# A change to a kernel

A Trainium2 kernel in Tile for eight cores. Each change is traced through the code before it is run; then its result is given, and at the end why.

## The inputs

From the reference program:

~~~python
kernel_name = 'mk_xattn_seq_d1_seqx_r8_237627'
_drawn_inputs = setup_float32
def setup_float32(seed: int=0):
    np.random.seed(seed)
    _w = jnp.asarray
    def _rec_inputs():
        import jax
        import jax.numpy as jnp
        _rk = jax.random.key(0)
        x = -0.0002928 + 1 * jax.random.normal(jax.random.fold_in(_rk, 1), (64, 64, 256), jnp.float32)
        _lenS = 64 - jax.random.randint(jax.random.fold_in(_rk, 7), (64,), 0, max(1, 64 // 4) + 1, jnp.int32)
        _lenS2 = 64 - jax.random.randint(jax.random.fold_in(_rk, 8), (64,), 0, max(1, 64 // 4) + 1, jnp.int32)
        _ctx_2048P = jax.random.normal(jax.random.fold_in(_rk, 11), (64, 16, 256), jnp.float32)
        _ctx_2048c = jax.random.dirichlet(jax.random.fold_in(_rk, 511), 0.3 * jnp.ones((16,), jnp.float32), (64, 64))
        _ctx_2048t = jnp.einsum('bsk,bkd->bsd', _ctx_2048c, _ctx_2048P)
        _ctx_2048t = _ctx_2048t * jax.lax.rsqrt(jnp.mean(jnp.square(_ctx_2048t)) + 1e-12) * 0.953939
        ctx_2048 = -1.39393e-06 + 0.999914 * (_ctx_2048t + 0.3 * jax.random.normal(jax.random.fold_in(_rk, 611), (64, 64, 256), jnp.float32))
        return (x, ctx_2048)
    x, ctx_2048 = _rec_inputs()
    def _L0_xattn_setup():
        import jax, jax.numpy as jnp
        import numpy as np
        N, C, S, S2, H, CTX = (4, 64, 256, 256, 8, 64)
        EPS = 1e-05
        key = jax.random.key(0)
        ks = jax.random.split(key, 6)
        sd = lambda fan: 1.0 / np.sqrt(fan)
        return {'input': jax.random.normal(ks[0], (N, C, S), jnp.float32), 'context': jax.random.normal(ks[1], (N, CTX, S2), jnp.float32), 'gamma': jnp.ones((C,), jnp.float32), 'beta': jnp.zeros((C,), jnp.float32), 'Wq': jax.random.normal(ks[2], (C * H, C), jnp.float32) * sd(C), 'bq': jnp.zeros((C * H,), jnp.float32), 'Wkv': jax.random.normal(ks[3], (C * H * 2, CTX), jnp.float32) * sd(CTX), 'bkv': jnp.zeros((C * H * 2,), jnp.float32), 'Wo': jax.random.normal(ks[4], (C, C * H), jnp.float32) * sd(C * H), 'bo': jnp.zeros((C,), jnp.float32)}
    _L0_xattn_all = _L0_xattn_setup()
    _L0_xattn_in = {k: v for k, v in _L0_xattn_all.items() if k in ('gamma', 'beta', 'Wq', 'bq', 'Wkv', 'bkv', 'Wo', 'bo')}
    del _L0_xattn_all
    return {'x': x, 'ctx_2048': ctx_2048, 'L0_xattn_gamma': _L0_xattn_in['gamma'], 'L0_xattn_beta': _L0_xattn_in['beta'], 'L0_xattn_Wq': _L0_xattn_in['Wq'], 'L0_xattn_bq': _L0_xattn_in['bq'], 'L0_xattn_Wkv': _L0_xattn_in['Wkv'], 'L0_xattn_bkv': _L0_xattn_in['bkv'], 'L0_xattn_Wo': _L0_xattn_in['Wo'], 'L0_xattn_bo': _L0_xattn_in['bo']}
def setup_float32(seed=0):
    import zlib
    import numpy as np
    out = dict(_drawn_inputs(seed))
    spreads = {'L0_xattn_gamma': (1.0, 0.2),
     'L0_xattn_beta': (0.0, 0.1),
     'L0_xattn_bq': (0.0, 0.1),
     'L0_xattn_bkv': (0.0, 0.1),
     'L0_xattn_bo': (0.0, 0.1)}
    factors = {}
    for name, (base, spread) in spreads.items():
        noise = np.random.default_rng([zlib.crc32(name.encode()), seed]).standard_normal(out[name].shape)
        drawn = base * np.exp(spread * noise) if base else spread * noise
        out[name] = jnp.asarray(drawn.astype(out[name].dtype))
    for name, factor in factors.items():
        out[name] = (out[name] * factor).astype(out[name].dtype)
    return out
def setup_inputs():
    return {k: jnp.asarray(v).astype(jnp.bfloat16) for k, v in setup_float32(0).items()}
~~~

## The kernel

This version passes the check below.

~~~python
from contextlib import ExitStack
from concourse import bass, mybir
from concourse.replica_groups import get_cc_xor_peer_info
BF16 = mybir.dt.bfloat16
F32 = mybir.dt.float32
ALU = mybir.AluOpType
ACTF = mybir.ActivationFunctionType
ENG = mybir.EngineType
CORES = ("core_a", "core_b", "hbm")
LOW, HIGH = 1e-24, 1e24
def input_shard_spec():
    return {"x": (CORES, None, None), "ctx_2048": (CORES, None, None)}
def col2(v):
    a = v[:]
    return bass.AP(tensor=a.tensor, offset=a.offset, ap=[[0, 2], [1, 64], [1, 1]])
def kernel(tc, ins, outs):
    nc = tc.nc
    x, ctx = ins["x"], ins["ctx_2048"]
    gamma, beta = ins["L0_xattn_gamma"], ins["L0_xattn_beta"]
    wq, bq = ins["L0_xattn_Wq"], ins["L0_xattn_bq"]
    wkv, bkv = ins["L0_xattn_Wkv"], ins["L0_xattn_bkv"]
    wo, bo = ins["L0_xattn_Wo"], ins["L0_xattn_bo"]
    out = outs[0]
    with ExitStack() as es:
        const = es.enter_context(tc.sbuf_pool(name="const", bufs=1))
        work = es.enter_context(tc.sbuf_pool(name="work", bufs=3))
        ps_s = es.enter_context(tc.psum_pool(name="ps_s", bufs=2))
        ps_z = es.enter_context(tc.psum_pool(name="ps_z", bufs=1))
        es.enter_context(tc.manual_schedule(engines={ENG.PE, ENG.DVE, ENG.Activation, ENG.SP, ENG.Pool}))
        x_sb = const.tile([128, 4, 256], BF16, name="x_sb")
        nc.sync.dma_start(out=x_sb[:, 0, :], in_=x[0:2].rearrange("t c s -> (t c) s"))
        wq_sb = const.tile([128, 4, 64], BF16, name="wq_sb")
        nc.sync.dma_start(out=wq_sb[:], in_=wq[:, :].rearrange("(h p) c -> p h c", p=128))
        wk_sb = const.tile([128, 4, 64], BF16, name="wk_sb")
        nc.sync.dma_start(out=wk_sb[:], in_=wkv[0:512, :].rearrange("(h p) c -> p h c", p=128))
        gb_sb = const.tile([128, 1], BF16, name="gb_sb")
        nc.sync.dma_start(out=gb_sb[:, 0:1], in_=col2(gamma))
        nc.sync.dma_start(out=x_sb[:, 1:4, :], in_=x[2:8].rearrange("(j t) c s -> (t c) j s", t=2))
        wo_sb = const.tile([64, 512], BF16, name="wo_sb")
        nc.sync.dma_start(out=wo_sb[:], in_=wo[:, :])
        wv_sb = const.tile([128, 4, 64], BF16, name="wv_sb")
        nc.sync.dma_start(out=wv_sb[:], in_=wkv[512:1024, :].rearrange("(h p) c -> p h c", p=128))
        bv_sb = const.tile([128, 4], BF16, name="bv_sb")
        nc.sync.dma_start(out=bv_sb[:], in_=bkv[512:1024].rearrange("(h p) -> p h", p=128))
        ctxd = const.tile([128, 8, 256], BF16, name="ctxd")
        for dup in range(2):
            nc.sync.dma_start(out=ctxd[64 * dup : 64 * dup + 64, 0:2], in_=ctx[0:2].rearrange("b d s -> d b s"))
        bo_sb = const.tile([128, 1], BF16, name="bo_sb")
        nc.sync.dma_start(out=bo_sb[:], in_=col2(bo))
        for dup in range(2):
            nc.sync.dma_start(out=ctxd[64 * dup : 64 * dup + 64, 2:8], in_=ctx[2:8].rearrange("b d s -> d b s"))
        bq_sb = const.tile([128, 4], BF16, name="bq_sb")
        beta_sb = const.tile([128, 64], BF16, name="beta_sb")
        nc.gpsimd.dma_start(out=beta_sb[:], in_=bass.AP(tensor=beta[:].tensor, offset=beta[:].offset, ap=[[0, 128], [1, 64]]))
        nc.gpsimd.dma_start(out=bq_sb[:], in_=bq[:].rearrange("(h p) -> p h", p=128))
        one = const.tile([128, 1], F32, name="one")
        nc.vector.memset(one[:, 0:1], 1.0)
        half = const.tile([128, 3], F32, name="half")
        nc.gpsimd.memset(half[:], -0.5)
        junk = const.tile([128, 256], BF16, name="junk")
        nc.scalar.activation(out=junk[:, 0:1], in_=one[:, 0:1], func=ACTF.Exp)
        warm = const.tile([128, 512], BF16, name="warm")
        nc.vector.memset(warm[:], 1.0)
        blk = const.tile([128, 2, 128], F32, name="blk")
        nc.vector.memset(blk[:, 0, :], 1.0 / 16384)
        mask = const.tile([128, 2, 1], F32, name="mask")
        nc.vector.memset(mask[:], 0.0)
        nc.vector.memset(mask[0:64, 0, :], 1.0)
        nc.vector.memset(mask[64:128, 1, :], 1.0)
        nc.vector.memset(blk[:, 1, :], 0.0)
        nc.vector.memset(blk[0:64, 1, 0:64], 1.0 / 16384)
        nc.vector.memset(blk[64:128, 1, 64:128], 1.0 / 16384)
        a_sb = [const.tile([128, 2, 2, 128], BF16, name=f"a_sb{hq}") for hq in range(2)]
        nc.gpsimd.memset(a_sb[0][:], 0.0)
        nc.gpsimd.memset(a_sb[1][:], 0.0)
        ident = const.tile([128, 128], BF16, name="ident")
        nc.gpsimd.memset(ident[:], 1.0)
        nc.gpsimd.affine_select(
            out=ident[:], in_=ident[:], pattern=[[-1, 128]], compare_op=ALU.is_equal,
            fill=0.0, base=0, channel_multiplier=1,
        )
        ctxT = const.tile([128, 8, 2, 65], BF16, name="ctxT")
        nc.gpsimd.memset(ctxT[:, :, :, 64:65], 1.0)
        w_ps = ps_s.tile([128, 2, 512], F32, name="s_ps")
        small = w_ps[:, 1, 0:32]
        early = ExitStack()
        ps_e = early.enter_context(tc.psum_pool(name="ps_e", bufs=1))
        bank = [ps_e.tile([128, 512], F32, name=f"bank{i}") for i in range(2)]
        a_ps = [ps_z.tile([128, 2, 512], F32, name="z_ps"), ps_s.tile([128, 2, 512], F32, name="s_ps")]
        def spin(n, w=512, dst=bank[1]):
            for _ in range(n):
                nc.tensor.matmul(dst[:, 0:w], lhsT=warm[:, 0:128], rhs=warm[:, 0:w], start=True, stop=True)
        st = const.tile([128, 4, 2], F32, name="st")
        stm = const.tile([128, 2, 2], F32, name="stm")
        sm = const.tile([128, 5, 2], F32, name="sm")
        m2 = const.tile([128, 5], F32, name="m2")
        nv = const.tile([128, 5], F32, name="nv")
        rs = const.tile([128, 5], F32, name="rs")
        nm = const.tile([128, 5], F32, name="nm")
        gbf = const.tile([128, 2], F32, name="gbf")
        qb_t = const.tile([128, 4, 64], F32, name="qb_t")
        qb_f = const.tile([128, 4], F32, name="qb_f")
        qb_b = const.tile([128, 4], BF16, name="qb_b")
        gs = [[const.tile([128, 2, 2, 256], BF16, name=f"g{j}_{hq}") for hq in range(2)] for j in range(4)]
        nb = const.tile([128, 2, 4], F32, name="nb")
        us = const.tile([128, 8], F32, name="us")
        xsw = const.tile([128, 256], BF16, name="xsw")
        xn = const.tile([128, 4, 256], BF16, name="xn")
        woT = const.tile([128, 4, 64], BF16, name="woT")
        junk2 = const.tile([128, 256], BF16, name="junk2")
        def square(j):
            nc.scalar.activation(out=junk[:], in_=x_sb[:, j, :], func=ACTF.Square, accum_out=st[:, j, 1:2])
        def total(j):
            nc.vector.tensor_scalar(
                out=junk2[:], in0=x_sb[:, j, :], scalar1=1.0, scalar2=0.0, op0=ALU.mult, op1=ALU.add, accum_out=st[:, j, 0:1],
            )
        def fold(hp):
            for par in range(2):
                r = slice(64 * par, 64 * par + 64)
                for t in range(2):
                    nc.tensor.matmul(
                        a_ps[hp // 2][64 * t : 64 * t + 64, par, 64 * (hp % 2) : 64 * (hp % 2) + 64],
                        lhsT=wq_sb[r, hp, :], rhs=wk_sb[r, hp, :], start=True, stop=True,
                    )
        def fold_out(hq, t, eng):
            r = slice(64 * t, 64 * t + 64)
            dst = a_sb[hq][r, t].rearrange("p h (a d) -> p a h d", a=2)
            src = a_ps[hq][r, :, 0:128].rearrange("p a (h d) -> p a h d", h=2)
            if eng is nc.scalar:
                nc.scalar.activation(out=dst, in_=src, func=ACTF.Identity, scale=gbf[r, 0:1])
            else:
                nc.vector.tensor_scalar(out=dst, in0=src, scalar1=gbf[r, 0:1], scalar2=None, op0=ALU.mult)
        def colsum(hq):
            for hi in range(2):
                c = 16 + 2 * hq + hi
                nc.tensor.matmul(small[:, c : c + 1], lhsT=a_sb[hq][:, 0, hi, :], rhs=warm[:, 0:1], start=True, stop=True)
        def first(t, hq, dst):
            for hi in range(2):
                nc.tensor.matmul(dst[:, 256 * hi : 256 * hi + 256], lhsT=a_sb[hq][:, t, hi, :], rhs=x_sb[:, 0, :], start=True, stop=True)
        def first_out(t, hq, src):
            nc.vector.scalar_tensor_tensor(
                out=gs[0][hq][:, t], in0=src.rearrange("p (h q) -> p h q", h=2), scalar=rs[:, t : t + 1],
                in1=nb[:, t, 2 * hq : 2 * hq + 2].unsqueeze(2).to_broadcast([128, 2, 256]), op0=ALU.mult, op1=ALU.add,
            )
        def moments(c, src):
            nc.vector.tensor_copy(out=sm[:, c, :], in_=src.rearrange("p (i k) -> p i k", k=2))
            yield
            nc.vector.tensor_tensor(out=m2[:, c], in0=sm[:, c, 0], in1=sm[:, c, 0], op=ALU.mult)
            yield
            nc.vector.tensor_tensor(out=nv[:, c], in0=sm[:, c, 1], in1=m2[:, c], op=ALU.subtract)
            yield
            nc.vector.tensor_scalar(out=nv[:, c], in0=nv[:, c], scalar1=0.0, scalar2=1e-5, op0=ALU.max, op1=ALU.add)
            yield
        def context(b0, b1, c_ps):
            n = 2 * (b1 - b0)
            c_ps = c_ps[:, 0 : 64 * n].rearrange("p (i d) -> p i d", d=64)
            for i in range(n):
                b, kt = b0 + i // 2, i % 2
                nc.tensor.transpose(c_ps[:, i, :], ctxd[64:128, b, 128 * kt : 128 * kt + 128], ident[64:128, 64:128])
            yield
            nc.vector.tensor_copy(out=ctxT[:, b0:b1, :, 0:64], in_=c_ps.rearrange("p (b k) d -> p b k d", k=2))
            yield
        def rsqrt(a, b):
            nc.gpsimd.tensor_tensor(out=rs[:, a:b], in0=nv[:, a:b], in1=half[:, 0 : b - a], op=ALU.pow)
        spin(5)
        square(0)
        total(0)
        nc.gpsimd.tensor_tensor(out=qb_t[:], in0=wq_sb[:], in1=beta_sb[:].unsqueeze(1).to_broadcast([128, 4, 64]), op=ALU.mult)
        nc.vector.tensor_tensor(
            out=stm[:], in0=st[:, 0:1, :].to_broadcast([128, 2, 2]), in1=mask[:].to_broadcast([128, 2, 2]), op=ALU.mult,
        )
        nc.tensor.matmul(small[:, 0:4], lhsT=blk[:, 0, :], rhs=stm[:].rearrange("p a b -> p (a b)"), start=True, stop=True)
        spin(1, 256)
        m = moments(slice(0, 2), small[:, 0:4])
        next(m)
        nc.vector.tensor_copy(out=gbf[:, 0:1], in_=gb_sb[:, 0:1])
        next(m)
        nc.vector.tensor_reduce(out=qb_f[:], in_=qb_t[:], op=ALU.add, axis=mybir.AxisListType.X)
        for hp in range(4):
            fold(hp)
        spin(1)
        spin(1, 128)
        next(m)
        nc.vector.tensor_tensor(out=qb_b[:], in0=qb_f[:], in1=bq_sb[:], op=ALU.add)
        next(m)
        rsqrt(0, 2)
        for j in range(1, 4):
            total(j)
        fold_out(0, 0, nc.scalar)
        fold_out(1, 0, nc.scalar)
        fold_out(0, 1, nc.scalar)
        fold_out(1, 1, nc.scalar)
        square(1)
        first(0, 0, bank[0])
        for hp in range(4):
            for par in range(2):
                r = slice(64 * par, 64 * par + 64)
                nc.tensor.matmul(small[r, 12 + hp : 13 + hp], lhsT=wk_sb[r, hp, :], rhs=qb_b[r, hp : hp + 1], start=True, stop=True)
        colsum(0)
        colsum(1)
        w = bank[1][:, 0:128].bitcast(BF16).rearrange("p (h c) -> p h c", c=64)
        for hp in range(4):
            nc.tensor.transpose(w[:, hp, :], wo_sb[:, 128 * hp : 128 * hp + 128], ident[0:64, 0:64])
        for j in range(2, 4):
            square(j)
        nc.vector.scalar_tensor_tensor(out=nm[:, 0:2], in0=sm[:, 0:2, 0], scalar=-1.0, in1=rs[:, 0:2], op0=ALU.mult, op1=ALU.mult)
        nc.vector.tensor_copy(out=us[:], in_=small[:, 12:20])
        def shift(t):
            nc.vector.scalar_tensor_tensor(
                out=nb[:, t, :], in0=us[:, 4:8], scalar=nm[:, t : t + 1], in1=us[:, 0:4], op0=ALU.mult, op1=ALU.add,
            )
        shift(0)
        nc.vector.tensor_copy(out=woT[:], in_=w)
        first_out(0, 0, bank[0])
        spin(2, dst=w_ps[:, 0, :])
        first(1, 0, bank[1])
        shift(1)
        bt_sb = const.tile([128, 4, 64], BF16, name="bt_sb")
        ob = const.tile([128, 1], F32, name="ob")
        c_ps = ps_z.tile([128, 2, 512], F32, name="z_ps")
        f = c_ps[:, 1, 128:384].rearrange("p (h d) -> p h d", d=64)
        o = c_ps[:, 0, 200:201]
        for hp in range(4):
            for par in range(2):
                r = slice(64 * par, 64 * par + 64)
                nc.tensor.matmul(f[r, hp, :], lhsT=wv_sb[r, hp, :], rhs=woT[r, hp, :], start=True, stop=True)
        for hp in range(4):
            for t in range(2):
                nc.tensor.matmul(o[64 * t : 64 * t + 64], lhsT=woT[:, hp, :], rhs=bv_sb[:, hp : hp + 1], start=hp == 0, stop=hp == 3)
        nc.scalar.copy(out=bt_sb[:], in_=f)
        first_out(1, 0, bank[1])
        def normed(j, eng):
            eng.tensor_scalar(
                out=xn[:, j, :], in0=x_sb[:, j, :], scalar1=rs[:, j + 1 : j + 2], scalar2=nm[:, j + 1 : j + 2],
                op0=ALU.mult, op1=ALU.add,
            )
        last = const.tile([64, 7, 256], BF16, name="last")
        res = [const.tile([128, 256], BF16, name=f"res{j}") for j in range(4)]
        every = [const.tile([128, 7, 256], BF16, name=f"every{j}") for j in range(4)]
        zt = [const.tile([128, 4, 256], BF16, name=f"zt{b}") for b in range(8)]
        p_t, z_t, zn_t = {}, {}, {}
        rc_all = const.tile([128, 16, 8], F32, name="rc_all")
        x_all = const.tile([128, 8, 4, 256], BF16, name="x_all")
        c_all = const.tile([128, 8, 8, 256], BF16, name="c_all")
        bad = const.tile([128, 1], F32, name="bad")
        flags = const.tile([128, 8], F32, name="flags")
        nc.gpsimd.memset(flags[:], 0.0)
        bt2 = const.tile([128, 4, 128], BF16, name="bt2")
        def unit(u):
            t, hq = (u % 2, u % 4 // 2) if u < 12 else (u % 4 // 2, u % 2)
            return 2 * (u // 4) + t, hq
        def scores(n):
            u, kt = n // 2, n % 2
            b, hq = unit(u)
            s_ps = ps_s.tile([128, 2, 512], F32, name="s_ps")
            for par in range(2):
                r = slice(64 * par, 64 * par + 64)
                nc.tensor.matmul(
                    s_ps[:, par, :], lhsT=ctxd[r, b, 128 * kt : 128 * kt + 128],
                    rhs=gs[b // 2][hq][r, b % 2].rearrange("p h q -> p (h q)"), start=True, stop=True,
                )
            p = p_t[n] = work.tile([128, 2, 2, 256], BF16, name="p", bufs=5)
            nc.scalar.activation(
                out=p[:].rearrange("p a h q -> p (a h q)"), in_=s_ps[:].rearrange("p a c -> p (a c)"), func=ACTF.Exp, scale=0.125,
            )
        z_ps = {}
        def mix(u, z, qt):
            for hi in range(2):
                for par in range(2):
                    for kt in range(2):
                        c = 65 * (2 * hi + par)
                        nc.tensor.matmul(
                            z[:, c : c + 65], lhsT=p_t[2 * u + kt][:, par, hi, 128 * qt : 128 * qt + 128],
                            rhs=ctxT[:, unit(u)[0], kt, :], start=kt == 0, stop=kt == 1,
                        )
        def values(u):
            z = z_ps[u] = ps_z.tile([128, 2, 512], F32, name="z_ps")
            for qt in range(2):
                mix(u, z[:, qt], qt)
            nc.vector.reciprocal(out=rc_all[:, u, :].rearrange("p (t h) -> p t h", t=2), in_=z[:, :, 0:260].rearrange("p t (h d) -> p t h d", d=65)[:, :, :, 64])
        def scale(u):
            zv = z_ps[u][:, :, 0:260].rearrange("p t (h d) -> p t h d", d=65)
            zn = zn_t[u] = work.tile([128, 2, 4, 64], BF16, name="zn")
            nc.vector.tensor_tensor(out=zn[:], in0=zv[:, :, :, 0:64], in1=rc_all[:, u, :].rearrange("p (t h) -> p t h", t=2).unsqueeze(3).to_broadcast([128, 2, 4, 64]), op=ALU.mult)
        def turn(u, copy=nc.vector.tensor_copy, t_ps=None):
            b, hq = unit(u)
            if t_ps is None:
                t_ps = ps_t.tile([128, 2, 256], BF16, name="t_ps")
            for qt in range(2):
                for hi in range(2):
                    nc.tensor.transpose(
                        t_ps[:, hi, 128 * qt : 128 * qt + 128],
                        zn_t[u][:, qt, 2 * hi : 2 * hi + 2, :].rearrange("p a d -> p (a d)"), ident[:],
                    )
            dst = zt[b][:, 2 * hq : 2 * hq + 2, :]
            if copy:
                copy(out=dst, in_=t_ps[:])
            return dst, t_ps
        def shifted(g_ps, j, hp):
            nc.vector.tensor_scalar(out=gs[j][hp // 2][:, :, hp % 2, :], in0=g_ps, scalar1=us[:, hp : hp + 1], scalar2=None, op0=ALU.add)
        def context_project(j, hp):
            tg = ps_m.tile([128, 2, 512], F32, name="m_ps")
            copies = context(2, 8, tg[:, 0, :].bitcast(BF16))
            next(copies)
            g_ps = tg[:, 1, :].rearrange("p (t s) -> p t s", t=2)
            for t in range(2):
                nc.tensor.matmul(g_ps[:, t, :], lhsT=a_sb[hp // 2][:, t, hp % 2, :], rhs=xn[:, j, :], start=True, stop=True)
            next(copies)
            shifted(g_ps, j, hp)
        def turn_project(u, j, hp=None, t=None, hq=None):
            tg = ps_m.tile([128, 2, 512], F32, name="m_ps")
            zt_out, t_ps = turn(u, None, tg[:, 0, 0:256].bitcast(BF16).rearrange("p (h q) -> p h q", h=2))
            for i in range(2):
                r = slice(64 * i, 64 * i + 64)
                if t is None:
                    w, v = a_sb[hp // 2][r, i, hp % 2, :], xn[r, j, :]
                else:
                    w, v = a_sb[hq][r, i, i, :], (xn[r, j, :] if i == t else xsw[r, :])
                nc.tensor.matmul(tg[:, i, 256:512], lhsT=w, rhs=v, start=True, stop=True)
            if t is None:
                shifted(tg[:, :, 256:512], j, hp)
            else:
                nc.vector.tensor_tensor(
                    out=gs[j][hq][:, t], in0=tg[:, :, 256:512], in1=us[:, 2 * hq : 2 * hq + 2].unsqueeze(2).to_broadcast([128, 2, 256]), op=ALU.add,
                )
            nc.vector.tensor_copy(out=zt_out, in_=t_ps)
        o_v = out[:, :, :].rearrange("(r j t) c s -> j (t c) r s", r=8, t=2)
        def finish(j, skip=False):
            f_ps = ps_g.tile([128, 256], F32, name="g_ps")
            if skip:
                nc.tensor.matmul(f_ps[:], lhsT=ident[:], rhs=x_sb[:, j, :], start=True, stop=False)
            for hp in range(4):
                for t in range(2):
                    nc.tensor.matmul(f_ps[64 * t : 64 * t + 64, :], lhsT=bt_sb[:, hp, :], rhs=zt[2 * j + t][:, hp, :], start=hp == 0 and not skip, stop=hp == 3)
            return f_ps
        def store(j, f_ps):
            nc.vector.scalar_tensor_tensor(out=res[j][:], in0=f_ps[:], scalar=ob[:], in1=x_sb[:, j, :], op0=ALU.add, op1=ALU.add)
        pieces = [
            (slice(0, 128), 0, every[0]), (slice(0, 128), 1, every[1]), (slice(0, 128), 2, every[2]),
            (slice(0, 64), 3, every[3]), (slice(64, 128), 3, last),
        ]
        def send_all():
            for arm in tc.SwitchCoreId([ENG.Pool, ENG.SP], n=128):
                rank = arm.logical % 8
                peers = [get_cc_xor_peer_info(arm.logical ^ rank ^ k, k) for k in range(1, 8)]
                inputs = [(x_all[:, rank], x_sb[:]), (c_all[0:64, rank], ctxd[0:64])]
                if rank:
                    to = get_cc_xor_peer_info(arm.logical, rank)
                    sends = [(5, *io) for io in inputs]
                    sends += [(i, dst[0 : r.stop - r.start, rank - 1, :], res[j][r]) for i, (r, j, dst) in enumerate(pieces)]
                    for i, dst, src in sends + [(6, flags[:, rank : rank + 1], bad[:])]:
                        cc.remote_dma(
                            dst, src, remote_sem=cc.sems[i],
                            pid=to.peer_pid, routing_id=to.peer_routing_id, dma_engine_mask=to.peer_dma_mask,
                        )
                else:
                    cc.wait_entry_barrier(synchronizes=[dst[:] for _, _, dst in pieces] + [x_all[:], c_all[:], flags[:]])
                    total = sum(bin(p.peer_dma_mask).count("1") for p in peers)
                    for i, (r, j, dst) in enumerate(pieces):
                        if i < 4:
                            nc.gpsimd.dma_start(out=o_v[j, :, 0, :], in_=res[j][:])
                        cc.wait_inc(cc.sems[i], total, acquire=[dst[:]])
                        nc.sync.dma_start(out=o_v[j, r, 1:8, :], in_=dst[0 : r.stop - r.start])
                    cc.wait_inc(cc.sems[5], 2 * total, acquire=[x_all[:], c_all[:]])
                    cc.wait_inc(cc.sems[6], total, acquire=[flags[:]])
                    nc.gpsimd.tensor_copy(out=flags[:, 0:1], in_=bad[:])
        def judge():
            r = rc_all[:].rearrange("p u h -> p (u h)")
            fit = const.tile([128, 128], F32, name="fit")
            nc.vector.tensor_scalar(out=fit[:], in0=r, scalar1=HIGH, scalar2=None, op0=ALU.is_le)
            nc.vector.scalar_tensor_tensor(out=fit[:], in0=r, scalar=LOW, in1=fit[:], op0=ALU.is_ge, op1=ALU.mult, accum_out=bad[:])
            nc.vector.tensor_scalar(out=bad[:], in0=bad[:], scalar1=-1.0, scalar2=128.0, op0=ALU.mult, op1=ALU.add)
        def tail(u):
            z = [ps_s.tile([128, 2, 512], F32, name="s_ps") for _ in range(2)]
            zv = [t[:, 0, 0:260].rearrange("p (h d) -> p h d", d=65) for t in z]
            zc = [work.tile([128, 2, 128], BF16, name=f"zc{q}", bufs=1) for q in range(2)]
            rc = [rc_all[:, u, 4 * q : 4 * q + 4] for q in range(2)]
            zn = [work.tile([128, 4, 64], BF16, name=f"zn{q}", bufs=1) for q in range(2)]
            for q in range(2):
                mix(u, z[q][:, 0, :], q)
            turn(u - 2, nc.scalar.copy)
            turn(u - 1, nc.scalar.copy, ps_z.tile([128, 2, 512], F32, name="z_ps")[:, 0, 0:256].bitcast(BF16).rearrange("p (h q) -> p h q", h=2))
            f0 = ps_g.tile([128, 256], F32, name="g_ps")
            nc.tensor.matmul(f0[:], lhsT=ident[:], rhs=x_sb[:, 3, :], start=True, stop=False)
            def part0(hp):
                nc.tensor.matmul(f0[:], lhsT=bt2[:, hp], rhs=zt[6][:, hp, :], start=False, stop=hp == 3)
            def rescale(q):
                nc.vector.reciprocal(out=rc[q], in_=zv[q][:, :, 64])
                nc.vector.tensor_tensor(
                    out=zn[q][:], in0=zv[q][:, :, 0:64], in1=rc[q].unsqueeze(2).to_broadcast([128, 4, 64]), op=ALU.mult,
                )
            def flip(q, t_ps):
                for hi in range(2):
                    nc.tensor.transpose(t_ps[:, hi, :], zn[q][:, 2 * hi : 2 * hi + 2, :].rearrange("p a d -> p (a d)"), ident[:])
            def flat():
                return ps_s.tile([128, 2, 512], F32, name="s_ps")[:, 0, 0:128].bitcast(BF16).rearrange("p (h q) -> p h q", h=2)
            rescale(0)
            part0(0)
            t0 = flat()
            flip(0, t0)
            part0(1)
            rescale(1)
            part0(2)
            part0(3)
            t1 = flat()
            flip(1, t1)
            nc.scalar.activation(out=res[3][0:64], in_=f0[0:64], func=ACTF.Identity, bias=ob[0:64])
            for q in range(2):
                nc.vector.tensor_copy(out=zc[q][:], in_=(t0, t1)[q])
            f1 = [ps_z.tile([128, 2, 512], F32, name="z_ps")[:, 0, 0:128], ps_t.tile([128, 128], F32, name="t_ps")[:]]
            qs = [slice(128 * q, 128 * q + 128) for q in range(2)]
            for q in (1, 0):
                nc.tensor.matmul(f1[q], lhsT=ident[:], rhs=x_sb[:, 3, qs[q]], start=True, stop=False)
            for q in range(2):
                for hp in range(2):
                    nc.tensor.matmul(f1[q], lhsT=bt2[:, hp], rhs=zt[7][:, hp, qs[q]], start=False, stop=False)
            for q in range(2):
                for hp in range(2, 4):
                    nc.tensor.matmul(f1[q], lhsT=bt2[:, hp], rhs=zc[q][:, hp - 2, :], start=False, stop=hp == 3)
            nc.scalar.activation(out=res[3][64:128, qs[0]], in_=f1[0][64:128], func=ACTF.Identity, bias=ob[64:128])
            nc.vector.tensor_scalar(out=res[3][64:128, qs[1]], in0=f1[1][64:128], scalar1=ob[64:128], scalar2=None, op0=ALU.add)
            judge()
        with tc.collective(replica_groups=[list(range(8))], shared_outs=[e[:] for e in (*every, last, x_all, c_all, flags)], sems=7) as cc:
            scores(0)
            scores(1)
            nc.tensor.matmul(c_ps[:, 1, 0:6], lhsT=blk[:, 1, :], rhs=st[:, 1:4, :].rearrange("p a b -> p (a b)"), start=True, stop=True)
            first(0, 1, bank[0])
            m = moments(slice(2, 5), c_ps[:, 1, 0:6])
            next(m)
            for _ in context(0, 2, c_ps[:, 0, :].bitcast(BF16)):
                pass
            next(m)
            nc.vector.tensor_scalar(out=nm[:, 2:5], in0=sm[:, 2:5, 0], scalar1=-1.0, scalar2=None, op0=ALU.mult)
            next(m)
            next(m)
            nc.vector.tensor_tensor(out=ob[:], in0=o, in1=bo_sb[:], op=ALU.add)
            for a, b in ((2, 3), (3, 5)):
                rsqrt(a, b)
                nc.gpsimd.tensor_tensor(out=nm[:, a:b], in0=nm[:, a:b], in1=rs[:, a:b], op=ALU.mult)
                for j in range(a - 1, b - 1):
                    normed(j, nc.gpsimd)
            nc.gpsimd.tensor_copy(
                out=bt2[:].rearrange("p h (a c) -> p h a c", a=2), in_=bt_sb[:].unsqueeze(2).to_broadcast([128, 4, 2, 64]),
            )
            for i in range(2):
                nc.sync.dma_start(out=xsw[64 * i : 64 * i + 64, :], in_=xn[64 - 64 * i : 128 - 64 * i, 3, :])
            scores(2)
            first_out(0, 1, bank[0])
            first(1, 1, bank[1])
            scores(3)
            first_out(1, 1, bank[1])
            early.close()
            middle = ExitStack()
            ps_m = middle.enter_context(tc.psum_pool(name="ps_m", bufs=1))
            for u in range(15):
                if u == 12:
                    middle.close()
                    ps_t = es.enter_context(tc.psum_pool(name="ps_t", bufs=1))
                    ps_g = es.enter_context(tc.psum_pool(name="ps_g", bufs=1))
                if u >= 1:
                    scores(2 * u + 3)
                values(u)
                scale(u)
                if u == 14:
                    nc.scalar.activation(out=res[2][:], in_=finish(2, skip=True)[:], func=ACTF.Identity, bias=ob[:])
                if u < 14:
                    scores(2 * u + 4)
                if u == 0:
                    context_project(1, 0)
                elif u < 10:
                    turn_project(u - 1, u // 4 + 1, u % 4)
                elif u < 12:
                    turn_project(u - 1, 3, t=u % 2, hq=1)
                elif u < 14:
                    turn(u - 1)
                if 12 <= u < 14:
                    store(u - 12, finish(u - 12))
                if 14 <= u < 14:
                    scores(2 * u + 4)
            tail(15)
            send_all()
        cnt = ps_t.tile([1, 8], F32, name="t_ps")
        nc.tensor.matmul(cnt[:], lhsT=one[:], rhs=flags[:], start=True, stop=True)
        count = const.tile([1, 2], F32, name="count")
        flag = const.tile([1, 1], mybir.dt.int32, name="flag")
        nc.vector.tensor_reduce(out=count[:, 0:1], in_=cnt[:], op=ALU.add, axis=mybir.AxisListType.X)
        nc.vector.tensor_scalar(out=flag[:], in0=count[:, 0:1], scalar1=0.5, scalar2=None, op0=ALU.is_ge)
        redo = nc.values_load(flag[0:1, 0:1], min_val=0, max_val=1, skip_runtime_bounds_check_because="is_ge gives 0 or 1")
        def careful_heads(c2, g, m, zt2):
            g3 = work.tile([128, 128], BF16, name="g3", bufs=1)
            nc.vector.tensor_copy(out=g3[:], in_=g.rearrange("p o s -> p (o s)"))
            c3 = work.tile([128, 256], BF16, name="c3", bufs=1)
            nc.vector.tensor_copy(out=c3[:], in_=c2[:, bass.ds(m, 1), :].rearrange("p o s -> p (o s)"))
            ct3 = work.tile([128, 2, 64], BF16, name="ct3", bufs=1)
            c_ps = ps_t.tile([128, 2, 64], BF16, name="t_ps")
            for kt in range(2):
                nc.tensor.transpose(c_ps[:, kt, :], c3[0:64, 128 * kt : 128 * kt + 128], ident[0:64, 0:64])
            nc.vector.tensor_copy(out=ct3[:], in_=c_ps[:])
            zq = work.tile([128, 2, 64], BF16, name="zq", bufs=1)
            for par in range(2):
                r = slice(64 * par, 64 * par + 64)
                s2 = ps_s.tile([128, 2, 512], F32, name="s_ps")
                nc.tensor.matmul(s2[:, 0, 0:256], lhsT=g3[r, :], rhs=c3[r, :], start=True, stop=True)
                mx = work.tile([128, 4], F32, name="mx", bufs=2)
                nc.vector.tensor_reduce(out=mx[:, 0:1], in_=s2[:, 0, 0:256], op=ALU.max, axis=mybir.AxisListType.X)
                nc.vector.tensor_scalar(out=mx[:, 1:2], in0=mx[:, 0:1], scalar1=-0.125, scalar2=None, op0=ALU.mult)
                p2 = work.tile([128, 256], BF16, name="p2", bufs=2)
                nc.scalar.activation(
                    out=p2[:], in_=s2[:, 0, 0:256], func=ACTF.Exp, scale=0.125, bias=mx[:, 1:2], accum_out=mx[:, 2:3],
                )
                nc.vector.reciprocal(out=mx[:, 3:4], in_=mx[:, 2:3])
                pt_ps = ps_t.tile([128, 2, 128], BF16, name="t_ps")
                for kt in range(2):
                    nc.tensor.transpose(pt_ps[:, kt, :], p2[:, 128 * kt : 128 * kt + 128], ident[:])
                pt = work.tile([128, 2, 128], BF16, name="pt", bufs=2)
                nc.vector.tensor_copy(out=pt[:], in_=pt_ps[:])
                z2 = ps_z.tile([128, 2, 512], F32, name="z_ps")
                for kt in range(2):
                    nc.tensor.matmul(z2[:, 0, 0:64], lhsT=pt[:, kt, :], rhs=ct3[:, kt, :], start=kt == 0, stop=kt == 1)
                nc.vector.tensor_scalar(out=zq[:, par, :], in0=z2[:, 0, 0:64], scalar1=mx[:, 3:4], scalar2=None, op0=ALU.mult)
            y_ps = ps_t.tile([128, 128], BF16, name="t_ps")
            nc.tensor.transpose(y_ps[:], zq[:].rearrange("p a d -> p (a d)"), ident[:])
            z_v = zt2[:].rearrange("p t h (q s) -> p (t h q) s", q=2)[:, bass.ds(m, 1), :]
            nc.vector.tensor_copy(out=z_v.rearrange("p o s -> p (o s)"), in_=y_ps[:])
        def careful(i):
            x2 = work.tile([128, 256], BF16, name="x2", bufs=1)
            nc.vector.tensor_copy(out=x2[:], in_=x_all[:].rearrange("p r j s -> p (r j) s")[:, bass.ds(i, 1), :].rearrange("p o s -> p (o s)"))
            c2 = work.tile([128, 16, 256], BF16, name="c2", bufs=1)
            c_v = c_all[:].rearrange("p r (j t) s -> p (r j) t s", t=2)[:, bass.ds(i, 1), :, :].rearrange("p o t s -> p (o t) s")
            nc.vector.tensor_copy(out=c2[:].rearrange("p (t e) s -> p t e s", e=8), in_=c_v.unsqueeze(2).to_broadcast([128, 2, 8, 256]))
            st2 = work.tile([128, 2], F32, name="st2", bufs=1)
            sm2 = work.tile([128, 2], F32, name="sm2", bufs=1)
            v2 = work.tile([128, 3], F32, name="v2", bufs=1)
            xn2 = work.tile([128, 256], BF16, name="xn2", bufs=1)
            nc.scalar.activation(out=junk[:], in_=x2[:], func=ACTF.Square, accum_out=st2[:, 1:2])
            nc.vector.tensor_scalar(out=junk2[:], in0=x2[:], scalar1=1.0, scalar2=0.0, op0=ALU.mult, op1=ALU.add, accum_out=st2[:, 0:1])
            m_ps = ps_t.tile([128, 2], F32, name="t_ps")
            nc.tensor.matmul(m_ps[:], lhsT=blk[:, 1, :], rhs=st2[:], start=True, stop=True)
            nc.vector.tensor_copy(out=sm2[:], in_=m_ps[:])
            nc.vector.tensor_tensor(out=v2[:, 0:1], in0=sm2[:, 0:1], in1=sm2[:, 0:1], op=ALU.mult)
            nc.vector.tensor_tensor(out=v2[:, 0:1], in0=sm2[:, 1:2], in1=v2[:, 0:1], op=ALU.subtract)
            nc.vector.tensor_scalar(out=v2[:, 0:1], in0=v2[:, 0:1], scalar1=0.0, scalar2=1e-5, op0=ALU.max, op1=ALU.add)
            nc.gpsimd.tensor_tensor(out=v2[:, 1:2], in0=v2[:, 0:1], in1=half[:, 0:1], op=ALU.pow)
            nc.vector.scalar_tensor_tensor(out=v2[:, 2:3], in0=sm2[:, 0:1], scalar=-1.0, in1=v2[:, 1:2], op0=ALU.mult, op1=ALU.mult)
            nc.vector.tensor_scalar(out=xn2[:], in0=x2[:], scalar1=v2[:, 1:2], scalar2=v2[:, 2:3], op0=ALU.mult, op1=ALU.add)
            g2 = work.tile([128, 2, 4, 256], BF16, name="g2", bufs=1)
            zt2 = work.tile([128, 2, 4, 256], BF16, name="zt2", bufs=1)
            for hp in range(4):
                g_ps = ps_g.tile([128, 2, 256], F32, name="g_ps")
                for t in range(2):
                    nc.tensor.matmul(g_ps[:, t, :], lhsT=a_sb[hp // 2][:, t, hp % 2, :], rhs=xn2[:], start=True, stop=True)
                nc.vector.tensor_scalar(out=g2[:, :, hp, :], in0=g_ps[:], scalar1=us[:, hp : hp + 1], scalar2=None, op0=ALU.add)
            with tc.For_i(0, 16, 1) as m:
                careful_heads(c2, g2[:].rearrange("p t h (q s) -> p (t h q) s", q=2)[:, bass.ds(m, 1), :], m, zt2)
            f_ps = ps_g.tile([128, 256], F32, name="g_ps")
            for hp in range(4):
                for t in range(2):
                    nc.tensor.matmul(f_ps[64 * t : 64 * t + 64, :], lhsT=bt_sb[:, hp, :], rhs=zt2[:, t, hp, :], start=hp == 0, stop=hp == 3)
            r2 = work.tile([128, 256], BF16, name="r2", bufs=1)
            nc.vector.scalar_tensor_tensor(out=r2[:], in0=f_ps[:], scalar=ob[:], in1=x2[:], op0=ALU.add, op1=ALU.add)
            nc.sync.dma_start(out=out[bass.ds(2 * i, 2)].rearrange("t c s -> (t c) s"), in_=r2[:])
        with tc.If(redo != 0):
            nc.vector.tensor_copy(out=x_all[:, 0], in_=x_sb[:])
            nc.vector.tensor_copy(out=c_all[0:64, 0], in_=ctxd[0:64])
            nc.sync.dma_start(out=c_all[64:128], in_=c_all[0:64])
            with tc.For_i(0, 32, 1) as i:
                careful(i)
~~~

## The check

Each version is built for the chip and then run in the instruction-level simulator with its race detector on. The run must end, and the outputs must be finite and agree with the reference within bounds. A version can fail by a data race, a semaphore race, a deadlock, NaN or inf, wrong values, a read of memory that it has not written, or a refusal by the build. The simulator fills memory that was never written with NaN and refuses most reads of bytes that still belong to an earlier tile. Tile gives a tile its slot at its first write; tiles of one tag take their slots in the order in which the code first writes them, while other ready work may be reordered; a deadlock over slots is found when the kernel is built. The race detector takes semaphore waits and drains, with what follows from them, as order. Queue order serves between TensorE's matmuls and transposes, except in the row-tile case below; on another engine it does not order a compute instruction's write after an earlier compute instruction's read, whatever the distance. It also counts as data races, when nothing orders them, two engines on one PSUM bank and 32-partition quadrant, reads included; two matmuls from different row tiles of one tiling mode into one bank and quadrant; and two Pool instructions in which different Q7 cores both read or both write the same 16 partitions, the cores being counted from each operand's start partition. A wait on an engine's compute instruction covers its earlier compute instructions. Most reads of SBUF or PSUM bytes last written under another tensor's name are refused, padding included.

## Change 1, to the kernel above

~~~diff
--- before.py
+++ after.py
@@ -55,8 +55,6 @@
         nc.gpsimd.dma_start(out=bq_sb[:], in_=bq[:].rearrange("(h p) -> p h", p=128))
         one = const.tile([128, 1], F32, name="one")
         nc.vector.memset(one[:, 0:1], 1.0)
-        half = const.tile([128, 3], F32, name="half")
-        nc.gpsimd.memset(half[:], -0.5)
         junk = const.tile([128, 256], BF16, name="junk")
         nc.scalar.activation(out=junk[:, 0:1], in_=one[:, 0:1], func=ACTF.Exp)
         warm = const.tile([128, 512], BF16, name="warm")
@@ -145,11 +143,9 @@
         def moments(c, src):
             nc.vector.tensor_copy(out=sm[:, c, :], in_=src.rearrange("p (i k) -> p i k", k=2))
             yield
-            nc.vector.tensor_tensor(out=m2[:, c], in0=sm[:, c, 0], in1=sm[:, c, 0], op=ALU.mult)
+            nc.vector.scalar_tensor_tensor(out=m2[:, c], in0=sm[:, c, 0], scalar=-1.0, in1=sm[:, c, 0], op0=ALU.mult, op1=ALU.mult)
             yield
-            nc.vector.tensor_tensor(out=nv[:, c], in0=sm[:, c, 1], in1=m2[:, c], op=ALU.subtract)
-            yield
-            nc.vector.tensor_scalar(out=nv[:, c], in0=nv[:, c], scalar1=0.0, scalar2=1e-5, op0=ALU.max, op1=ALU.add)
+            nc.vector.scalar_tensor_tensor(out=nv[:, c], in0=sm[:, c, 1], scalar=1e-5, in1=m2[:, c], op0=ALU.add, op1=ALU.add)
             yield
         def context(b0, b1, c_ps):
             n = 2 * (b1 - b0)
@@ -161,7 +157,7 @@
             nc.vector.tensor_copy(out=ctxT[:, b0:b1, :, 0:64], in_=c_ps.rearrange("p (b k) d -> p b k d", k=2))
             yield
         def rsqrt(a, b):
-            nc.gpsimd.tensor_tensor(out=rs[:, a:b], in0=nv[:, a:b], in1=half[:, 0 : b - a], op=ALU.pow)
+            nc.gpsimd.tensor_scalar(out=rs[:, a:b], in0=nv[:, a:b], scalar1=1e-5, scalar2=-0.5, op0=ALU.max, op1=ALU.pow)
         spin(5)
         square(0)
         total(0)
@@ -175,35 +171,35 @@
         next(m)
         nc.vector.tensor_copy(out=gbf[:, 0:1], in_=gb_sb[:, 0:1])
         next(m)
+        next(m)
+        rsqrt(0, 2)
         nc.vector.tensor_reduce(out=qb_f[:], in_=qb_t[:], op=ALU.add, axis=mybir.AxisListType.X)
         for hp in range(4):
             fold(hp)
         spin(1)
-        spin(1, 128)
-        next(m)
+        spin(1, 384)
         nc.vector.tensor_tensor(out=qb_b[:], in0=qb_f[:], in1=bq_sb[:], op=ALU.add)
-        next(m)
-        rsqrt(0, 2)
-        for j in range(1, 4):
+        total(1)
+        nc.vector.scalar_tensor_tensor(out=nm[:, 0:2], in0=sm[:, 0:2, 0], scalar=-1.0, in1=rs[:, 0:2], op0=ALU.mult, op1=ALU.mult)
+        for j in range(2, 4):
             total(j)
         fold_out(0, 0, nc.scalar)
         fold_out(1, 0, nc.scalar)
         fold_out(0, 1, nc.scalar)
         fold_out(1, 1, nc.scalar)
         square(1)
-        first(0, 0, bank[0])
         for hp in range(4):
             for par in range(2):
                 r = slice(64 * par, 64 * par + 64)
                 nc.tensor.matmul(small[r, 12 + hp : 13 + hp], lhsT=wk_sb[r, hp, :], rhs=qb_b[r, hp : hp + 1], start=True, stop=True)
         colsum(0)
         colsum(1)
+        first(0, 0, bank[0])
         w = bank[1][:, 0:128].bitcast(BF16).rearrange("p (h c) -> p h c", c=64)
         for hp in range(4):
             nc.tensor.transpose(w[:, hp, :], wo_sb[:, 128 * hp : 128 * hp + 128], ident[0:64, 0:64])
         for j in range(2, 4):
             square(j)
-        nc.vector.scalar_tensor_tensor(out=nm[:, 0:2], in0=sm[:, 0:2, 0], scalar=-1.0, in1=rs[:, 0:2], op0=ALU.mult, op1=ALU.mult)
         nc.vector.tensor_copy(out=us[:], in_=small[:, 12:20])
         def shift(t):
             nc.vector.scalar_tensor_tensor(
@@ -432,7 +428,6 @@
             next(m)
             nc.vector.tensor_scalar(out=nm[:, 2:5], in0=sm[:, 2:5, 0], scalar1=-1.0, scalar2=None, op0=ALU.mult)
             next(m)
-            next(m)
             nc.vector.tensor_tensor(out=ob[:], in0=o, in1=bo_sb[:], op=ALU.add)
             for a, b in ((2, 3), (3, 5)):
                 rsqrt(a, b)
~~~

### Trace

1. The diff, hunk by hunk.
 - Hunk 1 drops the SBUF tile `half` ([128, 3] F32, pool `const`) and its Pool memset to -0.5.
 - Hunk 2 rewrites `moments`: `m2` and `nv` come from `scalar_tensor_tensor`, the clamping `tensor_scalar` goes, and one `yield` goes with it.
 - Hunk 3 makes `rsqrt` a Pool `tensor_scalar` with `ALU.max` 1e-5 and `ALU.pow` -0.5, from `nv` to `rs`.
 - Hunk 4 reorders the early part: a third `next(m)` and `rsqrt(0, 2)` come ahead of the `qb_f` reduce; `spin(1, 128)` becomes `spin(1, 384)` into `bank[1]`; the `nm[:, 0:2]` line comes between `total(1)` and `total(2)`; `first(0, 0, bank[0])` comes after `colsum(1)`.
 - Hunk 5 drops one `next(m)` in the collective block.

2. The generator count. `moments` now yields after the copy into `sm`, after `m2`, and after `nv`: three yields. A fourth `next` would raise StopIteration while the kernel is being built. First use: `next(m)`, the `gbf` copy, `next(m)`, `next(m)`: three. Second use: `next(m)` before `context(0, 2, ...)`, one after it, and one after the `nm[:, 2:5]` line: three, the fourth being the one removed by hunk 5. After three calls the `nv` instruction has been traced in both uses, ahead of `rsqrt(0, 2)` and of `rsqrt(a, b)`. The counts agree.

3. The arithmetic. `m2 = (mean * -1.0) * mean`, which is minus the squared mean. `nv = (E[x^2] + 1e-5) + m2`, which is variance plus 1e-5. `rs = max(nv, 1e-5) ** -0.5`. The old form was `(max(var, 0) + 1e-5) ** -0.5`, and max(var + 1e-5, 1e-5) is the same number up to fp32 rounding. A negative base cannot reach `pow`, because the clamp is `op0`. Does anything else read `m2` or `nv` expecting the old sign? The `nm` lines read `sm[..., 0]` and `rs`, `first_out` reads `rs` and `nb`, and `normed` reads `rs` and `nm`. Only `moments` reads `m2`, and only `rsqrt` reads `nv`. Values are kept here.

4. Operands of the new instructions. `scalar_tensor_tensor` on `sm[:, c, 0]` and `m2[:, c]` takes SBUF fp32 tensors that start at partition 0, so both inputs lie in the same quadrant. That satisfies the Trainium skill's VectorE rule on two SBUF inputs. The Pool `tensor_scalar` reads `nv` and writes `rs`, both in SBUF, so the ban on GpSimd touching PSUM is not met. Both scalars are immediates. The Trainium skill does not say whether `pow` is allowed as a second op on this engine; the printed code already uses `ALU.pow` on Pool in a tensor form. No refusal is shown at this place.

5. The moved `nm[:, 0:2]` on DVE. It reads `rs[:, 0:2]`, written by Pool, whose input `nv[:, 0:2]` was written by DVE before it. Could this close a cycle under `manual_schedule`? Pool's queue ahead of `rsqrt(0, 2)` holds the DMA starts of `beta_sb` and `bq_sb`, memsets, `affine_select` and the `qb_t` product, which wait only on DMAs of `wq_sb` and `beta_sb` and on earlier Pool work. DVE reaches `nv` without waiting on `rs`. The reduce into `qb_f` waits on `qb_t`, earlier on Pool than `rsqrt`. No edge leads back, so there is no deadlock. Tile emits the cross-engine semaphores.

6. The PSUM side of hunk 4. `first(0, 0, bank[0])` reads `a_sb[0][:, 0]`, written by `fold_out(0, 0, nc.scalar)` above it, and `x_sb[:, 0, :]`. `bank[0]` has no other earlier writer, since `spin` defaults to `bank[1]`. Its reader, `first_out(0, 0, bank[0])`, still comes later in the code. The `small` matmuls with `r` use row tiles 0 and 64, but write partitions 0-63 and 64-127, so the two row tiles land in different quadrants. `spin(1, 384)` writes 384 fp32 columns of `bank[1]`, inside one 512-column bank, and the transposes into `w` follow on TensorE before any read of that bank. `qb_b` is still written by DVE before the matmuls that read it. Nothing breaks here.

7. The removed name `half`. Who still reads it? The old reader in `rsqrt` is rewritten by hunk 3. A search of the whole kernel finds one more, inside `careful(i)`: `nc.gpsimd.tensor_tensor(out=v2[:, 1:2], in0=v2[:, 0:1], in1=half[:, 0:1], op=ALU.pow)`. Does any hunk touch this line? The last hunk starts at old line 432, inside the `with tc.collective(...)` block, and covers only the removed `next(m)`. `careful` is defined well after that block, and no hunk reaches it. The line stays as printed.

8. Is `half` bound in some other way? The module level holds `BF16`, `F32`, `ALU`, `ACTF`, `ENG`, `CORES`, `LOW`, `HIGH` and the functions. Inside `kernel` the only assignment was `half = const.tile([128, 3], F32, name="half")`, now gone. Without it, Python looks the name up as a global and then as a builtin, and finds neither. Evaluating it raises NameError.

9. Is the line evaluated at all, given that the redo path is rare at run time? The code is `with tc.If(redo != 0):`, then `with tc.For_i(0, 32, 1) as i:` and `careful(i)`. These are context managers around an ordinary Python body; the condition is a register value that the chip tests, so the body must be traced to emit its instructions. `careful(i)` therefore runs while the kernel is built, whatever `flags` would hold. Statements ahead of the bad line in `careful` use names that are defined (`x_all`, `c_all`, `junk`, `junk2`, `blk`, `ps_t`), so tracing reaches it and stops there.

10. Weighing. The reordering, the generator counts and the new formula hold together in the main path. The fault is the stale read of `half` in the fallback path. It is certain on every schedule, comes during construction of the program, and precedes any simulated instruction. The forecast is that the build will fail with an undefined name in `careful`, which falls under a refusal by the build.

Verdict before the run: the build refuses it (chance of passing: 2 in 100).

### Result

The version was refused by the build.

~~~text
AssertionError: tensor_scalar on nc.gpsimd: op0=max and op1=pow must each be one of bypass, add, subtract, mult, max, min, is_equal, is_gt, is_ge, is_le, is_lt, the Pool engine's TENSOR_SCALAR op set (neuron-cc: NCC_IXCG966 "Instruction engine check failed (Pool)"; a bit-vector op pair is a Vector-engine-only form there, NCC_IBIR766). not_equal and the bit-vector ops run on nc.vector.tensor_scalar; divide, pow, mod and abs_max on neither engine's tensor_scalar
~~~

## Trying a fix

The message refuses a Pool tensor_scalar with op0=max and op1=pow; pow is in neither engine's tensor_scalar set. Only `rsqrt` as rewritten by the change has that pair, and `rsqrt(0, 2)` is traced first, long before `careful`. Step 4 let it through. Steps 7 to 9 name a second, hidden fault: the line in `careful(i)` still reads `half[:, 0:1]`, whose tile and memset the change removed. A repair can supply pow in the tensor_tensor form, which the passing kernel used on Pool, with `half` as exponent, and keep the clamp before it. A Pool `tensor_scalar` with max alone does that and leaves the shortened DVE chain in `moments` intact; restoring `half` mends both readers.

~~~diff
--- before.py
+++ after.py
@@ -56,4 +56,6 @@
         one = const.tile([128, 1], F32, name="one")
         nc.vector.memset(one[:, 0:1], 1.0)
+        half = const.tile([128, 3], F32, name="half")
+        nc.gpsimd.memset(half[:], -0.5)
         junk = const.tile([128, 256], BF16, name="junk")
         nc.scalar.activation(out=junk[:, 0:1], in_=one[:, 0:1], func=ACTF.Exp)
@@ -158,5 +160,6 @@
             yield
         def rsqrt(a, b):
-            nc.gpsimd.tensor_scalar(out=rs[:, a:b], in0=nv[:, a:b], scalar1=1e-5, scalar2=-0.5, op0=ALU.max, op1=ALU.pow)
+            nc.gpsimd.tensor_scalar(out=rs[:, a:b], in0=nv[:, a:b], scalar1=1e-5, scalar2=None, op0=ALU.max)
+            nc.gpsimd.tensor_tensor(out=rs[:, a:b], in0=rs[:, a:b], in1=half[:, 0 : b - a], op=ALU.pow)
         spin(5)
         square(0)
~~~

The pair max and pow is gone: max alone is in the printed op set, and pow returns to the form that passed. `half` holds its old 12 bytes of data per partition and serves widths 1 and 2. The clamped value passes through `rs` between two Pool instructions, a dependency that Tile tracks, on the same partitions. Three `next` calls still match three yields in each use. What remains is a fault in the reordered early part that the refusal hid; none is seen. Chance of passing: 90 in 100.

The patched version passed the check.

The pass confirms that `ALU.max` alone in a Pool `tensor_scalar`, followed by the tensor form of `pow`, builds and agrees with the reference; the patched version was not run on a chip. For the check the patch cures the fault. It keeps the shorter `moments` and the reordering, and gives up dropping `half` with its memset and the single Pool instruction in `rsqrt`. The NameError in `careful` was never met in a run.

## Why change 1 failed

The rule comes from the build's message: each op of a Pool `tensor_scalar` has to be in that instruction's own set. Before the change the Pool instruction in `rsqrt` was a `tensor_tensor`, with the exponent held in a tile, so that set did not apply to it.

Construction ends at the first call, `rsqrt(0, 2)`. The second fault rests on Python's own rule: a name with no binding raises NameError when its line is evaluated, and the body under `tc.If` is evaluated during the build.

On a chip. The build refuses this version, so no program exists and nothing reaches a chip.

The trace in hindsight. The refusal was forecast, but by a cause that was not the one met first. Step 4 looked at the deciding instruction and closed it with "No refusal is shown at this place", resting on `ALU.pow` in tensor form, which is another instruction; the refusal is exactly there. Step 9's "tracing reaches it and stops there" is false: tracing ends at `rsqrt(0, 2)`, far earlier. Step 10's "hold together in the main path" and its "undefined name in `careful`" as the failure are false for the same reason. Steps 7 and 8 named a real second fault, which the patched version does not have. The generator counts of step 2, three and three, are right. The patched version keeps the new `moments` and hunk 4's reordering, which settles both for the check.

To carry over. When a change moves an op such as `pow` from a tensor-tensor form to a tensor-scalar form on an engine, check the op against that instruction's own set. An op accepted in one form says nothing about the other.
